# A change to a kernel

A Trainium2 kernel in raw Bass. Each change is traced through the code before it is run; then its result is given, and at the end why.

## The inputs

The reference program's inputs, by name, type and shape:

~~~text
x: float32 [4, 512, 128]
ctx_1024: float32 [4, 32, 128]
L0_attn_gate_w: float32 [128, 1, 7]
L0_attn_gate_b: float32 [128]
L0_attn_cand_w: float32 [128, 1, 7]
L0_attn_cand_b: float32 [128]
L0_attn_log_decay: float32 [128]
L0_attn_out_w: float32 [128, 128]
L0_attn_out_b: float32 [128]
L0_attn_norm_w: float32 [128]
L0_xattn_ln1_g: float32 [128]
L0_xattn_ln1_b: float32 [128]
L0_xattn_ln2_g: float32 [128]
L0_xattn_ln2_b: float32 [128]
L0_xattn_Wq: float32 [128, 1024]
L0_xattn_Wkv: float32 [128, 2048]
L0_xattn_Wo: float32 [1024, 128]
L0_ffn_Wq: float32 [128, 128]
L0_ffn_bq: float32 [128]
L0_ffn_Wk: float32 [128, 128]
L0_ffn_bk: float32 [128]
L0_ffn_Wv: float32 [128, 128]
L0_ffn_bv: float32 [128]
L0_ffn_Wo: float32 [128, 128]
L0_ffn_bo: float32 [128]
L0_ffn_router_w: float32 [128, 1]
L0_ffn_router_b: float32 [1]
L0_ffn_W1: float32 [4, 128, 512]
L0_ffn_b1: float32 [4, 512]
L0_ffn_W2: float32 [4, 512, 128]
L0_ffn_b2: float32 [4, 128]
L0_ffn_ln1_g: float32 [128]
L0_ffn_ln1_b: float32 [128]
L0_ffn_ln2_g: float32 [128]
L0_ffn_ln2_b: float32 [128]
L1_attn_norm1_w: float32 [128]
L1_attn_norm2_w: float32 [128]
L1_attn_conv_w: float32 [128, 4]
L1_attn_conv_b: float32 [128]
L1_attn_wq: float32 [128, 128]
L1_attn_wk: float32 [128, 128]
L1_attn_wv: float32 [128, 128]
L1_attn_wb: float32 [128, 16]
L1_attn_wa: float32 [128, 16]
L1_attn_wo: float32 [128, 128]
L1_attn_wg: float32 [128, 345]
L1_attn_wu: float32 [128, 345]
L1_attn_wd: float32 [345, 128]
L1_xattn_Wq: float32 [128, 128]
L1_xattn_bq: float32 [128]
L1_xattn_Wk: float32 [128, 128]
L1_xattn_bk: float32 [128]
L1_xattn_Wv: float32 [128, 128]
L1_xattn_bv: float32 [128]
L1_xattn_Wo: float32 [128, 128]
L1_xattn_bo: float32 [128]
L1_ffn_ln1_w: float32 [128]
L1_ffn_ln2_w: float32 [128]
L1_ffn_wqkv: float32 [192, 128]
L1_ffn_wo: float32 [128, 128]
L1_ffn_gate_w: float32 [8, 128]
L1_ffn_w13: float32 [8, 512, 128]
L1_ffn_w2: float32 [8, 128, 256]
~~~

## The kernel

This version passes the check below. Parts that the changes do not touch are left out, as marked.

~~~python
from contextlib import ExitStack
import numpy as np
import concourse.bass as bass
from concourse import mybir
ALU = mybir.AluOpType
ACT = mybir.ActivationFunctionType
AX = mybir.AxisListType
F32 = mybir.dt.float32
I32 = mybir.dt.int32
BF16 = mybir.dt.bfloat16
B, T, D = 4, 512, 128
H, HD = 16, 8
# ... lines 13 to 16 left out
UNITS = H * QB
E0, C0 = 4, 4
E1, C1 = 8, 2
FI, FC = 345, 3
FW = FI // FC
TAPS, CTAPS = 7, 4
PV_AT = 7
BL = 4
# ... lines 25 to 32 stand in the diff
QK_AT = (1, 3)
VEC = {}
for _n, _w in (("gate_w", 7), ("cand_w", 7), ("gate_b", 1), ("cand_b", 1), ("log_decay", 1), ("out_b", 1),
               ("norm_w", 1), ("x_ln1_g", 1), ("x_ln1_b", 1), ("x_ln2_g", 1), ("x_ln2_b", 1), ("f_bq", 1),
               ("f_bk", 1), ("f_bo", 1), ("router_b", 1), ("f_b1", 16), ("f_b2", 4), ("f_ln1_g", 1),
               ("f_ln1_b", 1), ("f_ln2_g", 1), ("f_ln2_b", 1), ("norm1_w", 1), ("norm2_w", 1), ("conv_w", 4),
               ("conv_b", 1), ("c_bq", 1), ("c_bk", 1), ("c_bv", 1), ("c_bo", 1), ("m_ln1_w", 1), ("m_ln2_w", 1),
               ("eps_attn", 1), ("eps5", 1), ("eps6", 1), ("four", 1), ("head_mask", 16), ("tie_rank", 32)):
    VEC[_n] = (sum(w for _, w in VEC.values()), _w)
NVEC = sum(w for _, w in VEC.values())
GROUPS = {
    "wA": (("out_w", 128), ("ident", 128), ("ones", 128)),
# ... lines 45 to 51 stand in the diff
           ("cos", 512), ("sin", 512), ("causal", 128), ("sel", 1024)),
    "wM1": (("w13", 4096), ("w2", 2048)),
}
def program(nc, xT, ctxT, vecs, groups, out, stages=6):
    ctx = ExitStack()
    with ctx:
        def sb(name, cols, dt=F32):
            return ctx.enter_context(nc.sbuf_tensor(name, [128, cols], dt))
        sem_of = {}
        def sem(name):
            if name not in sem_of:
                sem_of[name] = ctx.enter_context(nc.semaphore(name))
            return sem_of[name]
        vec = sb("vec", NVEC)
        x_cur = sb("x_cur", B * T).rearrange("p (b t) -> p b t", b=B)
        x_aux = sb("x_aux", B * T).rearrange("p (b t) -> p b t", b=B)
        cent = sb("cent", B * T).rearrange("p (b t) -> p b t", b=B)
        dev = sb("dev", B * T).rearrange("p (b t) -> p b t", b=B)
# ... lines 70 to 74 left out
        reg2 = sb("reg2", max(width["wM0"], width["wM1"]))
        place = {"wB": reg1, "wD": reg1, "wM0": reg2, "wM1": reg2}
        for g in ("wA", "wC", "wE", "wF"):
            place[g] = sb(g + "_sb", width[g])
        wt = {}
        for g, cols in GROUPS.items():
            at = 0
            for n, w in cols:
# ... lines 83 to 89 stand in the diff
            c = VEC[name][0] + i
            return vec[:, c:c + n]
        class Carve:
            def __init__(self):
                self.at = 0
            def __call__(self, cols):
                a = arena[:, self.at:self.at + cols]
# ... lines 97 to 100 left out
        class Norm:
            count = 0
# ... lines 103 to 108 left out
            def tmp(self, buf, n):
                _, _, w, slot = self.chunks[n]
                return buf[:, slot, 0:w]
            def pe(self, e):
                def mean(n):
                    src, _, w, slot = self.chunks[n]
                    e.wait_ge(*self.ready[n])
                    if self.first >= 1:
                        e.wait_ge(sem("norm_done"), self.first)
                    e.matmul(ps[:, slot, 0:w], ones, src, start=True, stop=True).then_inc(sem("norm_mean"), 1)
                def var(n):
                    src, _, w, slot = self.chunks[n]
                    if not self.mean and self.first >= 1:
                        e.wait_ge(sem("norm_done"), self.first)
                    e.wait_ge(sem("norm_sq"), self.first + n + 1)
# ... lines 124 to 131 left out
            def act(self, e):
                if self.other_table:
                    e.preload_act_table_set("natural_log_exp_and_others")
                for n, (src, _, w, slot) in enumerate(self.chunks):
                    e.wait_ge(sem("norm_var"), self.first + n + 1)
                    e.activation(self.tmp(dev, n), ps[:, 4 + slot, 0:w], ACT.Ln,
                                 bias=v(self.eps)).then_inc(sem("norm_ln"), 1)
                    e.wait_ge(sem("norm_ln"), self.first + n + 1)
                    e.activation(self.tmp(dev, n), self.tmp(dev, n), ACT.Exp, scale=-0.5).then_inc(sem("norm_dev"), 1)
# ... lines 141 to 143 left out
            def dve_squares(self, e):
                for n, (src, dst, w, slot) in enumerate(self.chunks):
                    c = src
                    if self.mean:
                        c = self.tmp(cent, n)
                        e.wait_ge(sem("norm_mean"), self.first_mean + n + 1)
                        e.tensor_tensor(c, src, ps[:, slot, 0:w], ALU.subtract).then_inc(sem("norm_cent"), 1)
# ... lines 151 to 153 left out
                    if self.first:
                        e.wait_ge(sem("norm_done"), self.first)
                    e.tensor_tensor(self.tmp(dev, n), c, c, ALU.mult).then_inc(sem("norm_sq"), 1)
            def dve_scale(self, e):
                for n, (src, dst, w, slot) in enumerate(self.chunks):
                    c = self.tmp(cent, n) if self.mean else src
                    e.wait_ge(sem("norm_dev"), self.first + n + 1)
                    if self.gain is None:
                        e.tensor_tensor(dst, c, self.tmp(dev, n), ALU.mult).then_inc(sem("norm_done"), 1)
# ... lines 163 to 165 left out
                    else:
# ... lines 167 to 170 left out
                        e.tensor_scalar(dst, self.tmp(cent, n), v(self.bias), None,
                                        ALU.add).then_inc(sem("norm_done"), 1)
            def done(self, n):
                return sem("norm_done"), self.first + n + 1
# ... lines 175 to 194 left out
        def link(e, ins):
            link_count[0] += 1
            ins.then_inc(sem("dve_link"), 1)
            e.wait_ge(sem("dve_link"), link_count[0])
# ... lines 199 to 218 left out
        n_ctx = make_norm([(ctx_in[:, :], ctx_ln[:, :], B * S, 3)], [(sem("load_ctx"), 16)], gain="x_ln1_g",
                          bias="x_ln1_b", other_table=True)
        def b1_dve(e):
# ... lines 222 to 226 left out
            for n, (acc, w, b0) in enumerate(((cand, "cand_w", 0), (gate, "gate_w", PB))):
                for k in range(TAPS):
# ... lines 229 to 231 left out
                    else:
                        e.wait_ge(sem(f"tap{n}"), k)
                        e.scalar_tensor_tensor(out=acc[:, b0:, :], in0=src, scalar=v(w, k), in1=acc[:, b0:, :],
                                               op0=ALU.mult, op1=ALU.add).then_inc(sem(f"tap{n}"), 1)
            n_ctx.dve_squares(e)
            e.wait_ge(sem("load_x"), 16)
            for b in range(B):
# ... lines 239 to 241 left out
                e.tensor_tensor_scan(hid[:, b, :], decay.to_broadcast([128, T]), gate[:, b, :], 0.0, ALU.mult,
                                     ALU.add).then_inc(sem("b1_scan"), 1)
            for b in range(B):
                e.wait_ge(sem("b1_proj"), b + 1)
                e.scalar_tensor_tensor(out=y1[:, b, :], in0=ps[:, b, :], scalar=v("out_b"), in1=x_cur[:, b, :],
                                       op0=ALU.add, op1=ALU.add).then_inc(sem("b1_y"), 1)
            n_ctx.dve_scale(e)
            link(e, e.tensor_copy(wt_bf[:, 0:128], ident))
        def b1_act(e):
            e.wait_ge(sem("load_vec"), 16)
            e.activation(decay, v("log_decay"), ACT.Exp).then_inc(sem("b1_decay"), 1)
            for b in range(B):
# ... lines 254 to 260 left out
                e.activation(cand[:, b, :], cand[:, b, :], ACT.Tanh, bias=v("cand_b")).then_inc(sem("b1_cand"), 1)
# ... lines 262 to 267 left out
        def b1_pe(e):
# ... lines 269 to 279 left out
            for b in range(B):
# ... lines 281 to 283 left out
                e.matmul(ps[:, b, :], wt["out_w"], hid[:, b, :], start=True, stop=True).then_inc(sem("b1_proj"), 1)
# ... lines 285 to 290 left out
        def residual(name, k, prev):
            def f(e):
                for b in range(B):
                    e.wait_ge(*prev.done(b))
                    e.tensor_tensor(x_aux[:, b, :], x_aux[:, b, :], x_cur[:, b, :], ALU.add).then_inc(sem(name), 1)
# ... lines 296 to 300 left out
        if stages >= 2:
# ... lines 302 to 359 left out
            def b2_pe(e):
# ... lines 361 to 363 left out
                def proj(what, n):
                    b, hp = divmod(n, 8)
                    e.wait_ge(*n_lat.done(b))
                    free7((what, n))
                    e.matmul(ps[:, 7, :], (Wq if what == "q" else Wkv)[:, hp * 128:hp * 128 + 128], x_aux[:, b, :],
                             start=True, stop=True).then_inc(sem("bank7_written"), 1)
# ... lines 370 to 480 left out
            def b2_act(e):
# ... lines 482 to 487 left out
                def exp(P, r):
# ... lines 489 to 492 left out
                    e.activation(prob_of(P, r).rearrange("p (a k) -> p a k", a=2), score_banks(r), ACT.Exp,
                                 bias=x_neg[:, at_:at_ + 1], accum_out=x_sums[:, at_:at_ + 1]).then_inc(sem("exp_done"), 1)
# ... lines 495 to 601 left out
        def narrow(nth, src, src_ready, dst, tag, load, wq, wk, wv, wo, bias_v=None, rope=None):
# ... lines 603 to 656 left out
            def pe(e):
# ... lines 658 to 667 left out
                def pv(n_):
# ... lines 669 to 675 left out
                    q0 = p * 128 if causal else 0
# ... lines 677 to 687 left out
                for step in range(STEPS):
# ... lines 689 to 704 left out
                    if 0 <= m < 16 * NG:
# ... lines 706 to 714 left out
                        q0 = k * 128 if causal else 0
# ... lines 716 to 747 left out
            def act(e):
# ... lines 749 to 751 left out
                for step in range(STEPS):
# ... lines 753 to 765 left out
                    if 0 <= m < 16 * NG:
# ... lines 767 to 769 left out
                        q0 = u // 4 * 128 if causal else 0
                        e.activation(p_t[:, m % 8, q0:T], ps[:, S1 + m % S2, q0:T], ACT.Exp).then_inc(exp_done, 1)
            def split(e, b, which):
                for step in range(4):
                    for w in which:
                        s_, base = (split_q, split_k)[w], 4 * b
# ... lines 776 to 790 left out
            def dve(e):
                def qk(b, j):
# ... lines 793 to 796 left out
                    bank = ps[:, 7 if b else 4 + j, :]
# ... lines 798 to 829 left out
                for step in range(STEPS):
# ... lines 831 to 856 left out
                    if G % 4 == 1 and G // 4 < B and u == 0:
# ... lines 858 to 864 left out
                        if bias_v:
                            bias = wt[bias_v].rearrange("p (h d) -> p h d", h=H).unsqueeze(1).to_broadcast(
# ... lines 867 to 872 left out
            def pool(e):
# ... lines 874 to 879 left out
                def split_max(G):
# ... lines 881 to 887 left out
                    e.tensor_tensor(m_rest, m_t, pad[:, 0], ALU.subtract).then_inc(m_split, 1)
# ... lines 889 to 891 left out
                    e.tensor_tensor(pad[:, 2], m_rest, pad[:, 1], ALU.subtract).then_inc(m_split, 1)
                def combine(g):
# ... lines 894 to 896 left out
                    e.tensor_tensor(comb[:, :, 8 * (g % 4):8 * (g % 4) + 8], turned[:, g % 2, :, 0:HD],
                                    rs.unsqueeze(2).to_broadcast([128, 16, HD]), ALU.mult).then_inc(comb_done, 1)
# ... lines 899 to 911 left out
            def sp(e):
                for b in range(B):
# ... lines 914 to 927 left out
                    if b == 0:
                        e.wait_ge(ones_set, nth + 1)
                        for a in range(2):
                            e.dma_start(k_pack[a][ROWS:ROWS + 3, :, :],
                                        ones_row.unsqueeze(1).to_broadcast([3, H, T])).then_inc(ones_rows, 16)
# ... lines 933 to 938 left out
        if stages >= 3:
# ... lines 940 to 949 left out
            NI = E0 * C0
            def moe_pe(e):
                e.wait_ge(sem("load_wM0"), 16)
                def route(b):
                    e.wait_ge(*n3.done(b))
                    if b == 0:
                        e.wait_ge(*n3.done(3))
# ... lines 957 to 979 left out
            def moe_act(e):
                for n in range(B * NI):
# ... lines 982 to 984 left out
                    e.activation(act_r[:, n % 4, :], ps[:, n % 4, :], ACT.Relu,
                                 bias=v("f_b1", n % NI)).then_inc(sem("relu_done"), 1)
# ... lines 987 to 1029 left out
            def moe_sp(e):
                e.wait_ge(sem("b2_out"), B)
                e.dma_start(reg1[:, 0:width["wD"]], groups["wD"]).then_inc(sem("load_wD"), 16)
                if stages >= 4:
                    e.wait_ge(sem("b4_out"), OUT_OPS * (NCB - 1))
                    e.wait_ge(sem("b4_last_out"), OUT_OPS)
                else:
                    e.wait_ge(sem("moe_down"), B * NI)
                e.dma_start(reg2[:, 0:width["wM1"]], groups["wM1"]).then_inc(sem("load_wM1"), 16)
# ... lines 1039 to 1049 left out
        def gated(tag, per, rows, src, src_done, w_gate, w_up, w_down, act_r, weight=None, load=None, weight_ready=None,
                  extra=None):
            s_up, s_silu, s_prod, s_down = (sem(f"{tag}_{x}") for x in ("up", "silu", "prod", "down"))
# ... lines 1053 to 1110 left out
                        e.tensor_tensor(act_r[:, n % 4, :], act_r[:, n % 4, :], weight(b, i),
                                        ALU.mult).then_inc(s_in, 1)
            pe_steps.append(pe)
            act_steps.append(act)
            dve_steps.append(dve)
            if weight:
                pool_steps.append(pool)
# ... lines 1118 to 1143 stand in the diff
            halves = (slice(0, 2), slice(2, 4))
            scan, state, carry = ([sem(f"b4_{x}{a}") for a in range(2)] for x in ("scan", "state", "carry"))
            n = make_norm([(x_cur[:, b, :], xp[:, b, PADW:], T, b) for b in range(B)],
# ... lines 1147 to 1198 stand in the diff
                    e.wait_ge(*n4.done(b))
                for k in range(CTAPS):
                    if k == 0:
                        i = e.tensor_scalar(x_aux[:, :, :], xp[:, :, 0:T], v("conv_w"), None, ALU.mult)
                    else:
                        e.wait_ge(sem("b4_conv"), k)
# ... lines 1205 to 1271 stand in the diff
                            e.wait_ge(state[a], n_)
                        e.tensor_tensor(terms[:, slot, :, js, 0:HD],
                                        y4[:, n_, :, 0:HD].unsqueeze(2).to_broadcast([128, BL, 2, HD]),
                                        hist[:, n_, js, :].unsqueeze(1).to_broadcast([128, BL, 2, HD]),
                                        ALU.mult).then_inc(scan[a], 1)
                    for a, js in enumerate(halves):
                        e.wait_ge(scan[a], 3 * n_ + 1)
                        e.tensor_reduce(neg_delta[:, n_, :, js], terms[:, slot, :, js, :], AX.X,
                                        ALU.add).then_inc(scan[a], 1)
                    for a, js in enumerate(halves):
                        e.wait_ge(scan[a], 3 * n_ + 2)
                        e.tensor_tensor(rank1[:, n_ % 2, js, :, 0:BL],
                                        neg_delta[:, n_, :, js].rearrange("p l j -> p j l").unsqueeze(2).to_broadcast(
                                            [128, 2, HD, BL]),
                                        k4[:, n_, :, :].rearrange("p l d -> p d l").unsqueeze(1).to_broadcast(
                                            [128, 2, HD, BL]), ALU.mult).then_inc(scan[a], 1)
                    for a, js in enumerate(halves):
                        e.wait_ge(scan[a], 3 * n_ + 3)
                        e.wait_ge(carry[a], n_ + 1)
                        e.tensor_reduce(hist[:, n_ + 1, js, :], rank1[:, n_ % 2, js, :, :], AX.X,
                                        ALU.add).then_inc(state[a], 1)
                e.wait_ge(sem("b4_out"), OUT_OPS * (NCB - 2))
                outputs(e, NCB - 1, sem("b4_last_out"), 0)
                for b in range(B):
                    e.wait_ge(sem("b4_mix"), b + 1)
                    e.tensor_tensor(x_aux[:, b, :], ps[:, b, :], x_cur[:, b, :], ALU.add).then_inc(sem("b4_h"), 1)
            def outputs(e, ch, s_, base):
                count = [base]
                def then(i):
                    count[0] += 1
                    i.then_inc(s_, 1)
                    e.wait_ge(s_, count[0])
                q4 = q_raw.rearrange("p (n i) d -> p n i d", i=BL)
# ... lines 1305 to 1313 left out
                then(e.tensor_tensor(flat[:, :, 0:2], flat[:, :, 0:2], flat[:, :, 2:4], ALU.add))
                out_ = o_all[:, ch * CB * BL * 4:(ch + 1) * CB * BL * 4]
                then(e.tensor_tensor(out_, flat[:, :, 0], flat[:, :, 1], ALU.add))
                o4 = out_.rearrange("p (n i j) -> p n i j", i=BL, j=4)
                own = prod_o[ch % 2][:, 0:CB * BL * 4].rearrange("p (n i j) -> p n i j", i=BL, j=4)
                for s2 in range(BL):
                    then(e.tensor_tensor(own[:, :, s2:, :], neg_delta[:, blks, :BL - s2, :],
# ... lines 1321 to 1358 stand in the diff
                    for i in range(BL):
                        o = e.tensor_copy(terms[:, ch % 2 * CB:(ch % 2 + 1) * CB, i, :, HD],
# ... lines 1361 to 1373 stand in the diff
                    if ch + 2 < NCB:
# ... lines 1375 to 1381 stand in the diff
                    else:
                        e.wait_ge(sem("b4_last_out"), OUT_OPS)
                    cols_ = slice(ch * CB * BL, (ch + 1) * CB * BL)
                    for b in range(B):
                        for j in range(4):
                            i = e.matmul(ps[:, b, cols_], wt["o_s"][:, (b * 4 + j) * 128:(b * 4 + j + 1) * 128],
                                         o_tok[:, cols_, j], start=(j == 0), stop=(j == 3))
# ... lines 1389 to 1409 left out
        if stages >= 5:
# ... lines 1411 to 1421 left out
            def b5_pe(e):
                e.wait_ge(sem("load_wE"), 16)
                e.wait_ge(*fin5.done(B - 1))
                e.wait_ge(sem("load_ctx"), 16)
                e.matmul(ps[:, 4, 0:B * S], wt["c_Wk"], ctx_in[:, :], start=True, stop=True).then_inc(sem("b5_proj"), 1)
# ... lines 1427 to 1431 left out
                for b in range(B):
                    e.matmul(ps[:, b, :], wt["c_Wq"], x_cur[:, b, :], start=True, stop=True).then_inc(sem("b5_proj"), 1)
# ... lines 1434 to 1469 left out
            def b5_act(e):
                for b in range(B):
                    e.wait_ge(sem("b5_proj"), 3 + b)
                    e.activation(qc[:, b, :], ps[:, b, :], ACT.Identity, bias=v("c_bq")).then_inc(sem("b5_exp"), 1)
                for n_ in range(N5 + 3):
                    if n_ < N5:
                        e.wait_ge(sem("b5_shift"), n_ + 1)
                        e.activation(pc[:, n_ % 4, :, :], pc[:, n_ % 4, :, :], ACT.Exp).then_inc(sem("b5_exp"), 1)
# ... lines 1478 to 1485 left out
            def b5_dve(e):
# ... lines 1487 to 1497 left out
                def heads(b):
# ... lines 1499 to 1501 left out
                    e.tensor_scalar(oc[:, b % 2, :], ps[:, 4 + b % 2, :], v("c_bv"), None,
                                    ALU.add).then_inc(sem("b5_heads"), 1)
                def total(b):
                    e.wait_ge(sem("b5_out"), b + 1)
                    e.scalar_tensor_tensor(out=x_aux[:, b, :], in0=ps[:, 6 + b % 2, :], scalar=v("c_bo"),
                                           in1=x_cur[:, b, :], op0=ALU.add, op1=ALU.add).then_inc(sem("b5_sum"), 1)
                hs = lambda x: x.unsqueeze(2).to_broadcast([128, H, S])
                for n_ in range(N5 + 8):
                    if n_ < N5:
# ... lines 1511 to 1516 left out
                        e.tensor_tensor(pc[:, a, :, :], score, hs(st5[:, 0, a, :]),
                                        ALU.subtract).then_inc(sem("b5_shift"), 1)
# ... lines 1519 to 1541 left out
        if stages >= 6:
# ... lines 1543 to 1579 left out
            def r_exp(e, b):
                e.wait_ge(sem("r_shift"), b + 1)
                e.activation(r8[0], r8[0], ACT.Exp).then_inc(sem("r_exp"), 1)
            def r_wide(e, b, ex):
# ... lines 1584 to 1587 left out
                e.copy(wide_w[:, b % 2, ex, :], ps[:, 6 + ex % 2, :]).then_inc(sem("r_wide"), 1)
            def top2_a(e, b):
# ... lines 1590 to 1594 left out
                e.tensor_tensor(pr, lg, bc(r1[0]), ALU.subtract).then_inc(sem("r_shift"), 1)
# ... lines 1596 to 1686 left out
        def store(e):
            for b in range(B):
                e.wait_ge(*final.done(b))
# ... lines 1690 to 1694 left out
        def _(eng):
# ... lines 1696 to 1698 left out
        def _(eng):
# ... lines 1700 to 1702 left out
        def _(eng):
# ... lines 1704 to 1706 left out
        def _(eng):
# ... lines 1708 to 1710 left out
        def _(eng):
# ... lines 1712 to 1721 left out
def layouts(i):
    f = np.float32
    one = lambda a: np.asarray(a).reshape(-1, 1)
    vec = {
# ... lines 1726 to 1743 left out
        "tie_rank": np.tile(np.arange(E1, 0, -1).astype(f), (128, 4)),
    }
    for n, (_, w) in VEC.items():
        assert vec[n].shape == (128, w), (n, vec[n].shape)
    tr = np.transpose
    qkv = i["L1_ffn_wqkv"]
    group = np.repeat(np.arange(4), 4)
    mk = qkv[128:160].reshape(4, 8, 128)[group].reshape(128, 128)
    mv = qkv[160:192].reshape(4, 8, 128)[group].reshape(128, 128)
    swap = lambda w: w.reshape(16, 2, 4, 128)[:, ::-1].reshape(128, 128)
    inv = (1.0 / f(10000.0) ** (np.arange(0, HD, 2, dtype=f) / f(HD))).astype(f)
    ang = np.arange(T, dtype=f)[:, None] * inv[None, :]
# ... lines 1756 to 1763 stand in the diff
    wd = np.zeros((128, 3, 128), f)
    wd[:FW] = tr(i["L1_attn_wd"].reshape(3, FW, 128), (1, 0, 2))
    vm = (np.arange(128)[:, None, None] // 32 + 4 * np.arange(4)[None, :, None]
          == np.arange(128)[None, None, :] // 8).astype(f).reshape(128, 512)
    causal = np.where(np.arange(128)[None, :] > np.arange(128)[:, None], f(NEG), f(0))
    sel = np.zeros((128, 8, 128), f)
    for ex in range(8):
        sel[ex:24:8, ex] = 1.0
    mats = {
        "out_w": tr(i["L0_attn_out_w"]), "ident": np.eye(128, dtype=f), "ones": np.full((128, 128), 1.0 / D, f),
        "Wq": i["L0_xattn_Wq"], "Wkv": i["L0_xattn_Wkv"],
        "Wo": tr(i["L0_xattn_Wo"].reshape(8, 128, 128), (1, 0, 2)).reshape(128, 1024),
        "f_Wq": by_dim(i["L0_ffn_Wq"], 1), "f_Wk": by_dim(i["L0_ffn_Wk"], 1), "f_Wv": i["L0_ffn_Wv"],
        "f_bv": np.repeat(i["L0_ffn_bv"].reshape(1, 128), 128, 0),
# ... lines 1778 to 1786 stand in the diff
        "m_q": by_dim(tr(qkv[:128]), 1), "m_qr": by_dim(tr(swap(qkv[:128])), 1), "m_k": by_dim(tr(mk), 1),
        "m_kr": by_dim(tr(swap(mk)), 1), "m_v": tr(mv), "m_wo": group_rows(tr(i["L1_ffn_wo"])), "m_gate": tr(i["L1_ffn_gate_w"]),
        "cos": by_dim(cosT, 0), "sin": by_dim(sinT, 0), "causal": causal, "sel": sel.reshape(128, 1024),
        "w13": tr(i["L1_ffn_w13"], (2, 0, 1)).reshape(128, 4096),
        "w2": tr(i["L1_ffn_w2"].reshape(8, 128, 2, 128), (3, 0, 2, 1)).reshape(128, 2048),
    }
    arrays = {"xT": feature_major(i["x"]), "ctxT": feature_major(i["ctx_1024"]).reshape(128, B * S),
              "vecs": np.concatenate([vec[n] for n in VEC], 1)}
    for g, cols in GROUPS.items():
# ... lines 1796 to 1809 left out
~~~

## The check

Each version is built for the chip and then run in the instruction-level simulator with its race detector on. The run must end, and the outputs must be finite and agree with the reference within bounds. A version can fail by a data race, a semaphore race, a deadlock, NaN or inf, wrong values, a read of memory that it has not written, or a refusal by the build. The simulator fills memory that was never written with NaN and refuses most reads of bytes that still belong to an earlier tile. The race detector takes semaphore waits and drains, with what follows from them, as order. Queue order serves between TensorE's matmuls and transposes, except in the row-tile case below; on another engine it does not order a compute instruction's write after an earlier compute instruction's read, whatever the distance. It also counts as data races, when nothing orders them, two engines on one PSUM bank and 32-partition quadrant, reads included; two matmuls from different row tiles of one tiling mode into one bank and quadrant; and two Pool instructions in which different Q7 cores both read or both write the same 16 partitions, the cores being counted from each operand's start partition. A wait on an engine's compute instruction covers its earlier compute instructions. Most reads of SBUF or PSUM bytes last written under another tensor's name are refused, padding included.

## Change 1, to the kernel above

~~~diff
--- before.py
+++ after.py
@@ -25,8 +25,7 @@
 NB = T // BL
 CB = 16
 NCB = NB // CB
-QK_OPS = 19
-OUT_OPS = 5 + 2 * BL
+OUT_OPS = 4 + 2 * BL
 NEG = -1.0e30
 TURN_AT = 3
 PV_PARTS = ((), (), (), (), (), (0,), (1, 2), (3, 4))
@@ -45,7 +44,8 @@
     "wB": (("Wq", 1024), ("Wkv", 2048), ("Wo", 1024)),
     "wC": (("f_Wq", 128), ("f_Wk", 128), ("f_Wv", 128), ("f_bv", 128), ("f_Wo", 128), ("router", 128)),
     "wM0": (("W1", 2048), ("W2", 2048)),
-    "wD": (("q_s", 256), ("k_s", 256), ("v_s", 128), ("b_s", 32), ("a_s", 32), ("o_s", 2048), ("wg", FI),
+    "wD": (("g_wq", 128), ("g_wk", 128), ("g_wv", 128), ("g_wb", 128), ("g_wa", 128), ("pick_k", 256), ("pick_v", 128),
+           ("head_one", 128), ("head_pick", 32), ("o_s", 2048), ("wg", FI),
            ("wu", FI), ("wd", 384)),
     "wE": (("c_Wq", 128), ("c_Wk", 128), ("c_Wv", 128), ("c_Wo", 128), ("v_mask", 512)),
     "wF": (("m_q", 128), ("m_qr", 128), ("m_k", 128), ("m_kr", 128), ("m_v", 128), ("m_wo", 128), ("m_gate", 8),
@@ -83,7 +83,7 @@
                 wt[n] = place[g][:, at:at + w]
                 at += w
         wt_bf = sb("wt_bf", 256, BF16)
-        arena_cols = 28928
+        arena_cols = 28288
         arena = sb("arena", arena_cols)
         ps = ctx.enter_context(nc.psum_tensor("ps", [128, 8, 512], F32))
         def v(name, i=0, n=1):
@@ -1118,26 +1118,31 @@
         if stages >= 4:
             c = Carve()
             o_all = cent.rearrange("p b t -> p (b t)")
-            q_raw = c(T * HD).rearrange("p (t d) -> p t d", d=HD)
-            k_hat = c(T * HD).rearrange("p (t d) -> p t d", d=HD)
             y_flat = c(T * 12)
+            k_end_flat, q_raw_flat = c(T * HD), c(T * HD)
+            hist_flat = c((NB + 1) * 32)
+            terms_flat = c(2 * CB * 144)
+            rank1 = c(2 * 32 * (BL + 1)).rearrange("p (a j d l) -> p a j d l", a=2, j=4, l=BL + 1)
+            gamma = c(NB)
+            g_k, g_q = c(B * T), c(B * T)
             y = y_flat.rearrange("p (t w) -> p t w", w=12)
-            hist_flat = c((NB + 1) * 32)
+            k_end, q_raw = (x.rearrange("p (t d) -> p t d", d=HD) for x in (k_end_flat, q_raw_flat))
             hist = hist_flat.rearrange("p (n j d) -> p n j d", j=4, d=HD)
-            terms_flat = c(2 * CB * 144)
             terms = terms_flat.rearrange("p (c n i j d) -> p (c n) i j d", c=2, n=CB, i=BL, j=4)
-            alpha, beta, gamma, to_end, t_one, t_two = (c(T) for _ in range(6))
-            rank1 = c(2 * 32 * (BL + 1)).rearrange("p (a j d l) -> p a j d l", a=2, j=4, l=BL + 1)
-            k_sq = terms_flat[:, 0:T * HD].rearrange("p (t d) -> p t d", d=HD)
-            prod_k = terms_flat
-            q_sq = hist_flat[:, 0:T * HD].rearrange("p (t d) -> p t d", d=HD)
-            kk_dot = hist_flat[:, 0:3 * T].rearrange("p (s n i) -> p s n i", s=3, i=BL)
             xp = y_flat[:, 0:B * (T + CTAPS - 1)].rearrange("p (b t) -> p b t", b=B)
-            qk_dot = x_aux.rearrange("p s (n i) -> p s n i", i=BL)
-            prod_q = {1: reg2[:, 0:3072], 0: reg2[:, 0:4096], 2: reg2[:, 4096:6144], 3: o_all[:, 0:1024]}
+            xa_flat = x_aux.rearrange("p b t -> p (b t)")
+            qk_dot = xa_flat.rearrange("p (s n i) -> p s n i", s=BL, i=BL)
+            M = B * NB
+            g_alpha, g_beta = hist_flat[:, 0:BL * M], hist_flat[:, BL * M:2 * BL * M]
+            g_z, g_tmp = terms_flat[:, 0:BL * M], terms_flat[:, BL * M:BL * M + M]
+            g_pk, k_sq = y_flat[:, 0:6 * M], y_flat[:, 6 * M:10 * M]
+            r_k, r_q = q_raw_flat[:, 0:B * T], q_raw_flat[:, B * T:2 * B * T]
+            q_sq, g_to_end = k_end_flat[:, 0:B * T], k_end_flat[:, B * T:2 * B * T]
+            g_w, g_u, g_ke = (reg2[:, a * B * T:(a + 1) * B * T] for a in range(3))
+            g_gamma, g_gq = o_all, dev.rearrange("p b t -> p (b t)")
+            g_pq = (xa_flat, o_all[:, 0:3 * M], hist_flat[:, BL * M:BL * M + 2 * M], o_all[:, 3 * M:4 * M])
             OC = CB * BL * 32
             prod_o = [reg2[:, a * OC:(a + 1) * OC] for a in range(2)]
-            r_k, r_q, coef = dev[:, 0, :], dev[:, 1, :], dev[:, 2, :]
             neg_delta = reg2[:, T * HD:T * (HD + 4)].rearrange("p (n i j) -> p n i j", i=BL, j=4)
             o_tok = o_all.rearrange("p (t j) -> p t j", j=4)
             PADW = CTAPS - 1
@@ -1147,52 +1152,125 @@
                           [final.done(b) for b in range(B)], gain="norm1_w", eps="eps6", mean=False)
             add_norm(n)
             n4 = n
-            cols = [("a_s", 0), ("b_s", 0)] + [("k_s", d) for d in range(8)] + [("q_s", d) for d in range(8)] \
-                + [("v_s", j) for j in range(4)]
+            PAIR0 = (None, 0, 3, 5)
+            GAMMA, KE, WW, UU, QK, GQ = 0, 1, 9, 17, 21, 25
+            PICKS = 33
+            READY = {x: n_ + 1 for n_, x in enumerate(("gamma", "ke", "gq", "w", "u", "q0", "q1", "q2", "q3"))}
+            def by_i(x):
+                return x.rearrange("p (i m) -> p i m", i=BL)
+            def split_i(x):
+                return x.rearrange("p (i b n) -> p i b n", i=BL, b=B)
+            def tokens_by_i(x):
+                return x.rearrange("p b (n i) -> p i b n", i=BL)
             def b4_pe(e):
                 e.wait_ge(sem("load_wD"), 16)
                 e.wait_ge(sem("b4_xc"), 1)
-                for g, (w, d) in enumerate(cols):
-                    if 8 <= g < 10:
-                        e.wait_ge(sem("b4_act_read"), g - 7)
-                    elif 10 <= g < 18:
-                        e.wait_ge(sem("b4_dve_read"), g - 9)
-                    elif g >= 18:
-                        e.wait_ge(sem("b4_act_read"), g - 15)
+                def proj(w, bank, b):
+                    e.matmul(ps[:, bank, :], wt[w], x_aux[:, b, :], start=True, stop=True).then_inc(sem("b4_proj"), 1)
+                for b in range(B):
+                    proj("g_wa", b, b)
+                for b in range(B):
+                    proj("g_wb", 4 + b, b)
+                e.wait_ge(sem("b4_act_read"), 1)
+                for b in range(B):
+                    proj("g_wk", b, b)
+                e.wait_ge(sem("b4_act_read"), 2)
+                for b in range(B):
+                    e.wait_ge(sem("b4_square"), b + 1)
+                    e.matmul(ps[:, 4 + b, :], wt["head_one"], k_sq[:, b * T:b * T + T], start=True,
+                             stop=True).then_inc(sem("b4_sum"), 1)
+                for b in range(B):
+                    e.wait_ge(sem("b4_ln"), b + 1)
+                    proj("g_wv", 4 + b, b)
+                for b in range(B):
+                    e.wait_ge(sem("b4_khat"), b + 1)
+                    proj("g_wq", b, b)
+                e.wait_ge(sem("b4_dve_read"), 1)
+                for b in range(B):
+                    e.wait_ge(sem("b4_square"), B + b + 1)
+                    e.matmul(ps[:, 4 + b, :], wt["head_one"], q_sq[:, b * T:b * T + T], start=True,
+                             stop=True).then_inc(sem("b4_sum"), 1)
+                e.wait_ge(sem("b4_dve_read"), 2)
+                e.wait_ge(sem("b4_ln"), 2 * B)
+                for s_ in range(1, BL):
+                    e.wait_ge(sem("b4_prod"), s_)
+                    for x in range(PAIR0[s_], PAIR0[s_] + BL - s_):
+                        e.matmul(ps[:, x, :], wt["head_one"], g_pk[:, x * M:x * M + M], start=True,
+                                 stop=True).then_inc(sem("b4_dot"), 1)
+                def pick(g, matrix, source):
+                    if g >= 2:
+                        e.wait_ge(sem("b4_picked"), g - 1)
                     for b in range(B):
-                        i = e.matmul(ps[32 * b:32 * b + 32, g % 8, :], wt[w][:, d * 32:d * 32 + 32], x_aux[:, b, :],
-                                     start=True, stop=True)
-                    i.then_inc(sem("b4_proj"), 1)
+                        rhs = source(b)
+                        cols_ = rhs.shape[1] if len(rhs.shape) == 2 else rhs.shape[1] * rhs.shape[2]
+                        i = e.matmul(ps[32 * b:32 * b + 32, 6 + g % 2, 0:cols_], matrix, rhs, start=True, stop=True)
+                    i.then_inc(sem("b4_pick"), 1)
+                def whole(x):
+                    return lambda b: split_i(x)[:, :, b, :]
+                pick_k = [wt["pick_k"][:, d * 32:d * 32 + 32] for d in range(HD)]
+                pick_v = [wt["pick_v"][:, j * 32:j * 32 + 32] for j in range(4)]
+                e.wait_ge(sem("b4_ready"), READY["ke"])
+                pick(GAMMA, pick_k[0], lambda b: split_i(g_gamma)[:, BL - 1, b, :])
+                for d in range(HD):
+                    pick(KE + d, pick_k[d], whole(g_ke))
+                e.wait_ge(sem("b4_ready"), READY["w"])
+                for d in range(HD):
+                    pick(WW + d, pick_k[d], whole(g_w))
+                e.wait_ge(sem("b4_ready"), READY["u"])
+                for j in range(4):
+                    pick(UU + j, pick_v[j], whole(g_u))
+                for s_ in range(BL):
+                    e.wait_ge(sem("b4_ready"), READY[f"q{s_}"])
+                    view = g_pq[s_].rearrange("p (i b n) -> p i b n", i=BL - s_, b=B)
+                    pick(QK + s_, wt["head_pick"], lambda b: view[:, :, b, :])
+                for d in range(HD):
+                    pick(GQ + d, pick_k[d], whole(g_gq))
             def b4_act(e):
                 e.wait_ge(sem("b4_conv"), CTAPS)
                 e.activation(x_aux[:, :, :], x_aux[:, :, :], ACT.Silu, bias=v("conv_b")).then_inc(sem("b4_xc"), 1)
-                e.wait_ge(sem("b4_proj"), 1)
-                e.activation(alpha, ps[:, 0, :], ACT.Sigmoid, bias=v("four")).then_inc(sem("b4_act_read"), 1)
-                e.wait_ge(sem("b4_proj"), 2)
-                e.activation(beta, ps[:, 1, :], ACT.Sigmoid).then_inc(sem("b4_act_read"), 1)
+                e.wait_ge(sem("b4_proj"), B)
+                e.activation(split_i(g_alpha), tokens_by_i(ps[:, 0:B, :]), ACT.Sigmoid,
+                             bias=v("four")).then_inc(sem("b4_act_read"), 1)
+                e.wait_ge(sem("b4_proj"), 2 * B)
+                e.activation(split_i(g_beta), tokens_by_i(ps[:, B:2 * B, :]), ACT.Sigmoid).then_inc(sem("b4_act_read"), 1)
                 e.preload_act_table_set("natural_log_exp_and_others")
-                e.wait_ge(sem("b4_dve_read"), 8)
-                e.activation(k_sq, k_hat, ACT.Square).then_inc(sem("b4_square"), 1)
-                for g in range(10, 18):
-                    e.wait_ge(sem("b4_proj"), g + 1)
-                    e.copy(q_raw[:, :, g - 10], ps[:, g % 8, :]).then_inc(sem("b4_act_read"), 1)
-                for n_, r in enumerate((r_k, r_q)):
-                    if n_:
-                        e.wait_ge(sem("b4_act_read"), 10)
-                        e.activation(q_sq, q_raw, ACT.Square).then_inc(sem("b4_square"), 1)
-                    e.wait_ge(sem("b4_len"), n_ + 1)
-                    e.activation(r, r, ACT.Ln, bias=v("eps6")).then_inc(sem("b4_ln"), 1)
-                    e.wait_ge(sem("b4_ln"), n_ + 1)
-                    e.activation(r, r, ACT.Exp, scale=-0.5).then_inc(sem("b4_rlen"), 1)
+                for n_, (sq, r, first) in enumerate(((k_sq, r_k, 2 * B), (q_sq, r_q, 4 * B))):
+                    for b in range(B):
+                        e.wait_ge(sem("b4_proj"), first + b + 1)
+                        e.activation(sq[:, b * T:b * T + T], ps[:, b, :], ACT.Square).then_inc(sem("b4_square"), 1)
+                    for b in range(B):
+                        x, done = r[:, b * T:b * T + T], n_ * B + b + 1
+                        e.wait_ge(sem("b4_sum"), done)
+                        e.activation(x, ps[:, 4 + b, :], ACT.Ln, bias=v("eps6")).then_inc(sem("b4_ln"), 1)
+                        e.wait_ge(sem("b4_ln"), done)
+                        e.activation(x, x, ACT.Exp, scale=-0.5).then_inc(sem("b4_rlen"), 1)
+                def picked(g):
+                    bank = ps[:, 6 + g % 2, :]
+                    full = bank.rearrange("p (i n) -> p i n", i=BL)
+                    e.wait_ge(sem("b4_pick"), g + 1)
+                    if g == GAMMA:
+                        i = e.copy(gamma, bank[:, 0:NB])
+                    elif g < WW:
+                        i = e.copy(k_end[:, :, g - KE].rearrange("p (n i) -> p i n", i=BL), full)
+                    elif g < QK:
+                        i = e.copy(y[:, :, g - WW].rearrange("p (n i) -> p i n", i=BL), full)
+                    elif g < GQ:
+                        s_ = g - QK
+                        i = e.copy(qk_dot[:, s_, :, s_:].rearrange("p n i -> p i n"), full[:, 0:BL - s_, :])
+                    else:
+                        i = e.copy(q_raw[:, :, g - GQ].rearrange("p (n i) -> p i n", i=BL), full)
+                    i.then_inc(sem("b4_picked"), 1)
+                for g in range(QK):
+                    picked(g)
                 e.wait_ge(sem("b4_solved"), 1)
                 for n_ in range(NB):
                     for a, js in enumerate(halves):
                         if n_:
                             e.wait_ge(state[a], n_)
                         e.activation(rank1[:, n_ % 2, js, :, BL], hist[:, n_, js, :], ACT.Copy,
-                                     scale=gamma[:, BL * n_ + BL - 1:BL * n_ + BL]).then_inc(carry[a], 1)
-            def per_d(x, n_=HD):
-                return x.unsqueeze(2).to_broadcast([128, T, n_])
+                                     scale=gamma[:, n_:n_ + 1]).then_inc(carry[a], 1)
+                    if n_ < PICKS - QK:
+                        picked(QK + n_)
             def b4_dve(e):
                 link(e, e.memset(xp[:, :, 0:PADW], 0.0))
                 for b in range(B):
@@ -1205,67 +1283,76 @@
                         i = e.scalar_tensor_tensor(out=x_aux[:, :, :], in0=xp[:, :, k:k + T], scalar=v("conv_w", k),
                                                    in1=x_aux[:, :, :], op0=ALU.mult, op1=ALU.add)
                     i.then_inc(sem("b4_conv"), 1)
-                for g in range(2, 10):
-                    e.wait_ge(sem("b4_proj"), g + 1)
-                    e.tensor_copy(k_hat[:, :, g - 2], ps[:, g % 8, :]).then_inc(sem("b4_dve_read"), 1)
-                e.wait_ge(sem("b4_square"), 1)
-                e.tensor_reduce(r_k, k_sq, AX.X, ALU.add).then_inc(sem("b4_len"), 1)
+                a_, b_, g_, e_, z_ = (by_i(x) for x in (g_alpha, g_beta, g_gamma, g_to_end, g_z))
+                e.wait_ge(sem("b4_act_read"), 1)
+                link(e, e.tensor_copy(g_[:, 0, :], a_[:, 0, :]))
+                e.memset(e_[:, 3, :], -1.0)
+                link(e, e.tensor_scalar(e_[:, 2, :], a_[:, 3, :], -1.0, None, ALU.mult))
+                for i in range(1, BL):
+                    o = e.tensor_tensor(g_[:, i, :], g_[:, i - 1, :], a_[:, i, :], ALU.mult)
+                    if i == BL - 1:
+                        o.then_inc(sem("b4_ready"), 1)
+                        break
+                    e.tensor_tensor(e_[:, 2 - i, :], e_[:, 3 - i, :], a_[:, 3 - i, :], ALU.mult)
+                    link(e, o)
+                    link(e, e.nop())
+                for b in range(B):
+                    e.wait_ge(sem("b4_rlen"), b + 1)
+                    e.tensor_tensor(split_i(g_k)[:, :, b, :], tokens_by_i(ps[:, b:b + 1, :])[:, :, 0, :],
+                                    tokens_by_i(r_k[:, b * T:b * T + T].unsqueeze(1))[:, :, 0, :],
+                                    ALU.mult).then_inc(sem("b4_khat"), 1)
                 e.wait_ge(sem("b4_act_read"), 2)
-                blk = lambda x: x.rearrange("p (n i) -> p n i", i=BL)
-                a_, g_, e_, t1, t2, cf = (blk(x) for x in (alpha, gamma, to_end, t_one, t_two, coef))
-                link(e, e.tensor_copy(gamma, alpha))
-                for i in range(1, BL):
-                    link(e, e.tensor_tensor(g_[:, :, i], g_[:, :, i - 1], a_[:, :, i], ALU.mult))
-                e.tensor_tensor(t1[:, :, 1:], a_[:, :, 1:], a_[:, :, :BL - 1], ALU.mult).then_inc(sem("b4_decay"), 1)
-                e.wait_ge(sem("b4_decay"), 1)
-                link(e, e.tensor_tensor(t2[:, :, 2:], t1[:, :, 2:], a_[:, :, :BL - 2], ALU.mult))
-                e.memset(e_[:, :, 3], -1.0)
-                e.tensor_scalar(e_[:, :, 2], a_[:, :, 3], -1.0, None, ALU.mult)
-                e.tensor_scalar(e_[:, :, 1], t1[:, :, 3], -1.0, None, ALU.mult)
-                link(e, e.tensor_scalar(e_[:, :, 0], t2[:, :, 3], -1.0, None, ALU.mult))
-                for g in range(18, 22):
-                    e.wait_ge(sem("b4_proj"), g + 1)
-                    e.scalar_tensor_tensor(out=y[:, :, g - 10], in0=ps[:, g % 8, :], scalar=-1.0, in1=beta,
-                                           op0=ALU.mult, op1=ALU.mult).then_inc(sem("b4_dve_read"), 1)
-                e.wait_ge(sem("b4_rlen"), 1)
-                e.tensor_tensor(k_hat, k_hat, per_d(r_k), ALU.mult).then_inc(sem("b4_khat"), 1)
-                e.wait_ge(sem("b4_square"), 2)
-                link(e, e.tensor_reduce(r_q, q_sq, AX.X, ALU.add))
-                e.nop().then_inc(sem("b4_len"), 1)
-                e.wait_ge(sem("b4_dve_read"), 12)
-                e.wait_ge(sem("b4_khat"), 1)
-                k4, q4, y4 = (x.rearrange("p (n i) d -> p n i d", i=BL) for x in (k_hat, q_raw, y))
-                span = (None, a_, t1, t2)
-                def dots(red, out_, s_):
-                    view = red[:, 0:NB * (BL - s_) * HD].rearrange("p (n i d) -> p n i d", n=NB, d=HD)
-                    return e.tensor_reduce(out_[:, :, s_:], view, AX.X, ALU.add)
-                def spread(x, i0, i1, w):
-                    return x[:, :, i0:i1].unsqueeze(3).to_broadcast([128, NB, i1 - i0, w])
+                e.wait_ge(sem("b4_khat"), B)
+                link(e, e.tensor_tensor(g_z, g_k, g_beta, ALU.mult))
+                e.wait_ge(sem("b4_proj"), 4 * B)
+                e.scalar_tensor_tensor(out=split_i(g_u), in0=tokens_by_i(ps[:, B:2 * B, :]), scalar=-1.0,
+                                       in1=split_i(g_beta), op0=ALU.mult, op1=ALU.mult).then_inc(sem("b4_dve_read"), 1)
+                e.wait_ge(sem("b4_ready"), READY["gamma"])
+                link(e, e.tensor_tensor(g_w, g_z, g_gamma, ALU.mult))
                 for s_ in range(1, BL):
-                    view = prod_k[:, 0:NB * (BL - s_) * HD].rearrange("p (n i d) -> p n i d", n=NB, d=HD)
-                    link(e, e.tensor_tensor(view, k4[:, :, s_:, :], k4[:, :, :BL - s_, :], ALU.mult))
-                    link(e, dots(prod_k, kk_dot[:, s_ - 1], s_))
-                    link(e, e.tensor_tensor(kk_dot[:, s_ - 1, :, s_:], kk_dot[:, s_ - 1, :, s_:], span[s_][:, :, s_:],
-                                            ALU.mult))
-                    link(e, e.tensor_tensor(kk_dot[:, s_ - 1, :, s_:], kk_dot[:, s_ - 1, :, s_:],
-                                            blk(beta)[:, :, s_:], ALU.mult))
-                link(e, e.tensor_tensor(coef, gamma, beta, ALU.mult))
-                link(e, e.tensor_tensor(y[:, :, 0:HD], k_hat, per_d(coef), ALU.mult))
-                tmp12 = prod_k[:, 0:NB * 12].rearrange("p (n w) -> p n w", w=12)
-                for i in range(1, BL):
-                    for s_ in range(1, i + 1):
-                        c_ = kk_dot[:, s_ - 1, :, i].unsqueeze(2).to_broadcast([128, NB, 12])
-                        link(e, e.tensor_tensor(tmp12, y4[:, :, i - s_, :], c_, ALU.mult))
-                        link(e, e.tensor_tensor(y4[:, :, i, :], y4[:, :, i, :], tmp12, ALU.subtract))
+                    link(e, e.tensor_tensor(z_[:, s_:, :], z_[:, s_:, :], a_[:, 1:BL + 1 - s_, :], ALU.mult))
+                    w = (BL - s_) * M
+                    e.tensor_tensor(g_pk[:, PAIR0[s_] * M:PAIR0[s_] * M + w], g_z[:, s_ * M:], g_k[:, 0:w],
+                                    ALU.mult).then_inc(sem("b4_prod"), 1)
+                e.wait_ge(sem("b4_rlen"), 2 * B)
+                e.tensor_tensor(split_i(g_q), tokens_by_i(ps[:, 0:B, :]),
+                                tokens_by_i(r_q.rearrange("p (b t) -> p b t", b=B)), ALU.mult).then_inc(sem("b4_dve_read"), 1)
+                e.tensor_tensor(g_ke, g_k, g_to_end, ALU.mult).then_inc(sem("b4_ready"), 1)
+                e.wait_ge(sem("b4_dve_read"), 2)
+                e.tensor_tensor(g_gq, g_q, g_gamma, ALU.mult).then_inc(sem("b4_ready"), 1)
+                e.wait_ge(sem("b4_prod"), BL - 1)
+                for x in (g_w, g_u):
+                    x_ = by_i(x)
+                    for i in range(1, BL):
+                        for s_ in range(1, i + 1):
+                            pair = PAIR0[s_] + i - s_
+                            e.wait_ge(sem("b4_dot"), pair + 1)
+                            link(e, e.tensor_tensor(g_tmp, ps[:, pair, :], x_[:, i - s_, :], ALU.mult))
+                            o = e.tensor_tensor(x_[:, i, :], x_[:, i, :], g_tmp, ALU.subtract)
+                            if i == s_ == BL - 1:
+                                o.then_inc(sem("b4_ready"), 1)
+                                e.wait_ge(sem("b4_ready"), READY["w" if x is g_w else "u"])
+                            else:
+                                link(e, o)
+                for s_ in range(BL):
+                    w = (BL - s_) * M
+                    if s_:
+                        q_ = by_i(g_q)[:, s_:, :]
+                        link(e, e.tensor_tensor(q_, q_, a_[:, 1:BL + 1 - s_, :], ALU.mult))
+                    if s_ in (1, 3):
+                        e.wait_ge(sem("b4_picked"), GAMMA + 1)
+                    e.tensor_tensor(g_pq[s_], g_q[:, s_ * M:], g_k[:, 0:w], ALU.mult).then_inc(sem("b4_ready"), 1)
+                    e.wait_ge(sem("b4_ready"), READY[f"q{s_}"])
                 e.memset(hist[:, 0, :, :], 0.0).then_inc(sem("b4_solved"), 1)
-                e.wait_ge(sem("b4_qk"), 7)
-                link(e, e.tensor_tensor(k_hat, k_hat, per_d(to_end), ALU.mult))
                 e.wait_ge(sem("b4_solved"), 1)
-                e.wait_ge(sem("b4_qk"), QK_OPS)
+                e.wait_ge(sem("b4_picked"), QK)
+                k4, y4 = (x.rearrange("p (n i) d -> p n i d", i=BL) for x in (k_end, y))
                 for n_ in range(NB):
                     ch = n_ // CB
                     if n_ % CB == 0:
                         e.wait_ge(sem("b4_vset"), ch + 1)
+                    if n_ == 2 * CB:
+                        e.wait_ge(sem("b4_picked"), PICKS)
                     slot = n_ % (2 * CB)
                     for a, js in enumerate(halves):
                         if n_:
@@ -1321,38 +1408,7 @@
                                          qk_dot[:, s2, blks, s2:].unsqueeze(3).to_broadcast([128, CB, BL - s2, 4]),
                                          ALU.mult))
                     then(e.tensor_tensor(o4[:, :, s2:, :], o4[:, :, s2:, :], own[:, :, s2:, :], ALU.subtract))
-                then(e.tensor_tensor(out_.rearrange("p (t j) -> p t j", j=4), out_.rearrange("p (t j) -> p t j", j=4),
-                                     r_q[:, ch * CB * BL:(ch + 1) * CB * BL].unsqueeze(2).to_broadcast(
-                                         [128, CB * BL, 4]), ALU.mult))
             def b4_pool(e):
-                k4, q4 = (x.rearrange("p (n i) d -> p n i d", i=BL) for x in (k_hat, q_raw))
-                spans = [x.rearrange("p (n i) -> p n i", i=BL) for x in (alpha, alpha, t_one, t_two)]
-                count = [0]
-                def then(i, wait=True):
-                    count[0] += 1
-                    i.then_inc(sem("b4_qk"), 1)
-                    if wait:
-                        e.wait_ge(sem("b4_qk"), count[0])
-                def view(s_):
-                    return prod_q[s_][:, 0:NB * (BL - s_) * HD].rearrange("p (n i d) -> p n i d", n=NB, d=HD)
-                def product(s_):
-                    then(e.tensor_tensor(view(s_), q4[:, :, s_:, :], k4[:, :, :BL - s_, :], ALU.mult))
-                def dots(s_):
-                    x = view(s_)
-                    then(e.tensor_tensor(x[:, :, :, 0:4], x[:, :, :, 0:4], x[:, :, :, 4:8], ALU.add))
-                    then(e.tensor_tensor(x[:, :, :, 0:2], x[:, :, :, 0:2], x[:, :, :, 2:4], ALU.add))
-                    then(e.tensor_tensor(qk_dot[:, s_, :, s_:], x[:, :, :, 0], x[:, :, :, 1], ALU.add))
-                e.wait_ge(sem("b4_khat"), 1)
-                e.wait_ge(sem("b4_act_read"), 10)
-                product(1)
-                dots(1)
-                for s_ in (0, 2, 3):
-                    product(s_)
-                for s_ in (2, 3, 0):
-                    dots(s_)
-                for s_ in (1, 2, 3):
-                    then(e.tensor_tensor(qk_dot[:, s_, :, s_:], qk_dot[:, s_, :, s_:], spans[s_][:, :, s_:], ALU.mult))
-                assert count[0] == QK_OPS
                 def vset(ch):
                     for a in range(2 if ch >= 2 else 0):
                         e.wait_ge(scan[a], 3 * CB * (ch - 1))
@@ -1361,13 +1417,10 @@
                                           y[:, ch * CB * BL + i:(ch + 1) * CB * BL:BL, HD:12])
                     o.then_inc(sem("b4_vset"), 1)
                 e.wait_ge(sem("b4_solved"), 1)
+                e.wait_ge(sem("b4_picked"), QK)
                 vset(0)
                 vset(1)
-                e.wait_ge(sem("b4_square"), 2)
-                e.tensor_tensor(q_raw, q_raw, gamma.unsqueeze(2).to_broadcast([128, T, HD]),
-                                ALU.mult).then_inc(sem("b4_qdecay"), 1)
-                e.wait_ge(sem("b4_qdecay"), 1)
-                e.wait_ge(sem("b4_rlen"), 2)
+                e.wait_ge(sem("b4_picked"), PICKS)
                 for ch in range(NCB - 1):
                     for a in range(2):
                         e.wait_ge(scan[a], 3 * CB * ch + 3 * CB)
@@ -1375,7 +1428,7 @@
                         vset(ch + 2)
                     outputs(e, ch, sem("b4_out"), OUT_OPS * ch)
             def b4_pe2(e):
-                e.wait_ge(sem("b4_dve_read"), 12)
+                e.wait_ge(sem("b4_ready"), READY["u"])
                 for ch in range(NCB):
                     if ch < NCB - 1:
                         e.wait_ge(sem("b4_out"), OUT_OPS * (ch + 1))
@@ -1756,8 +1809,10 @@
     cos, sin = np.cos(ang).astype(f), np.sin(ang).astype(f)
     cosT = np.tile(np.concatenate([cos, cos], 1).T, (16, 1))
     sinT = np.tile(np.concatenate([-sin, sin], 1).T, (16, 1))
-    ws = i["L1_attn_wq"], i["L1_attn_wk"]
-    dhv = lambda w: np.repeat(tr(w.reshape(128, 16, 8), (0, 2, 1)), 2, 2).reshape(128, 256)
+    row_h, row_d = np.arange(128)[:, None] // HD, np.arange(128)[:, None] % HD
+    col_h, col_half = np.arange(32)[None, :] // 2, np.arange(32)[None, :] % 2
+    pick_k = np.concatenate([(row_h == col_h) & (row_d == d) for d in range(HD)], 1).astype(f)
+    pick_v = np.concatenate([(row_h == col_h) & (row_d == 4 * col_half + j) for j in range(4)], 1).astype(f)
     o_s = np.zeros((4, 16, 2, 4, 4, 128), f)
     for b in range(4):
         o_s[b, :, :, b] = i["L1_attn_wo"].reshape(16, 2, 4, 128)
@@ -1778,9 +1833,10 @@
         "f_Wo": group_rows(i["L0_ffn_Wo"]), "router": np.repeat(i["L0_ffn_router_w"], 128, 1),
         "W1": tr(i["L0_ffn_W1"], (1, 0, 2)).reshape(128, 2048),
         "W2": tr(i["L0_ffn_W2"].reshape(16, 128, 128), (1, 0, 2)).reshape(128, 2048),
-        "q_s": dhv(ws[0]), "k_s": dhv(ws[1]),
-        "v_s": tr(i["L1_attn_wv"].reshape(128, 32, 4), (0, 2, 1)).reshape(128, 128),
-        "b_s": np.repeat(i["L1_attn_wb"], 2, 1), "a_s": np.repeat(i["L1_attn_wa"], 2, 1),
+        "g_wq": i["L1_attn_wq"], "g_wk": i["L1_attn_wk"], "g_wv": i["L1_attn_wv"],
+        "g_wb": np.repeat(i["L1_attn_wb"], HD, 1), "g_wa": np.repeat(i["L1_attn_wa"], HD, 1),
+        "pick_k": pick_k, "pick_v": pick_v, "head_one": (row_h == row_h.T).astype(f),
+        "head_pick": (row_h == col_h).astype(f),
         "o_s": o_s.reshape(128, 2048), "wg": i["L1_attn_wg"], "wu": i["L1_attn_wu"], "wd": wd.reshape(128, 384),
         "c_Wq": tr(i["L1_xattn_Wq"]), "c_Wk": tr(i["L1_xattn_Wk"]), "c_Wv": tr(i["L1_xattn_Wv"]),
         "c_Wo": tr(i["L1_xattn_Wo"]), "v_mask": vm,
~~~

### Trace

1. Hunks in order, with B=4, T=512, BL=4, NB=128, M=512, CB=16.
 - Constants: `QK_OPS` goes, and `OUT_OPS` falls from 13 to 12.
 - Group `wD` (reg1): new weights.
 - `arena_cols`: 28928 to 28288.
 - Stage 4 carve: `g_*` buffers alias hist, terms, y, k_end, reg2, cent, dev and x_aux.
 - `b4_pe`: `proj` on banks 0-7, head sums, dots on banks 0-5, `pick` on banks 6-7. Semaphores `b4_sum`, `b4_dot`, `b4_pick`, `b4_picked`, `b4_ready`, `b4_prod`.
 - `b4_act`: whole-bank sigmoids, squares, Ln/Exp, `picked`.
 - `b4_dve`: decay, k, z, w, u, q, solve, `g_pq`; scan waits.
 - `outputs`: r_q multiply removed. `b4_pool`: dot work removed. `b4_pe2`: new wait. `layouts`: new matrices.

2. Space. The new carve is y 6144, k_end and q_raw 8192, hist 4128, terms 4608, rank1 320, gamma 128, g_k and g_q 4096: 27616 columns, within 28288. `wD` goes from 3826 to 4306 columns and sets reg1 (wB is 3584), so +480 against -640 in the arena. Total SBUF shrinks. Carves of other stages are left out.

3. `outputs` count. The removed `then(...)` is one of 13, and `OUT_OPS = 4 + 2 * BL` = 12. Consistent.

4. PE and ACT, first half. `g_wa` fills banks 0-3 (`b4_proj` 1-4), `g_wb` banks 4-7 (5-8). ACT waits for 4, then 8, and reads four banks in one instruction. The Trainium skill's advanced-details page says one instruction may read several PSUM banks. `g_wk` into banks 0-3 waits `b4_act_read` 1; the head sums into banks 4-7 wait `b4_act_read` 2 and `b4_square` b+1. `g_wv` in bank 4+b waits `b4_ln` b+1. DVE reads bank b only after `b4_rlen` b+1, which follows ACT's square of it. `g_wq` in bank b waits `b4_khat` b+1. No two engines meet in a bank.

5. PE and ACT, second half. The q sums wait `b4_dve_read` 1, given by `g_u` after reading banks 4-7. ACT's q squares wait `b4_proj` 17 to 20. `g_q` waits `b4_rlen` 8. Dots wait `b4_dve_read` 2 and `b4_ln` 8, then `b4_prod` 1, 2, 3. Pairs are 0-2, 3-4, 5: banks 0-5, `b4_dot` 6 at the end. Could PE and DVE block each other? DVE's three products need no later PE work, so the chain advances.

6. Picks. `READY` is gamma 1, ke 2, gq 3, w 4, u 5, q0-q3 6-9; DVE increments in exactly that order. For g=2 the pick waits `b4_picked` 1, so bank 6 is emptied; for g=32 it waits 31, the copy of g=30 in the same bank. ACT does picks 0-20 before `b4_solved`, and 21-32 inside scan trips 0-11. DVE waits for 33 only at n_=32, and ACT's trips 0-11 need only `state` up to 11. No cycle.

7. Aliases. `g_pq[0]` is all of x_aux, and `qk_dot` is the same bytes. ACT writes `qk_dot[:, 0]` only after pick 21, the sole reader of `g_pq[0]`, is complete. `g_pq[2]` lies at hist columns 2048-3071, blocks 64-95; the scan reaches block 64 at n_=63, after the `PICKS` wait. `g_pq[1]` overwrites `g_gamma` behind `b4_picked` 1. `y` overwrites `g_pk` after picks, hence after all dots. `prod_o` and `o_all` are written by Pool behind `PICKS`. These close.

8. Decay block on DVE. For i=1 it issues g_1 as `o`, then `e_[:, 1, :] = e_[:, 2, :] * a_3..` style `e.tensor_tensor(e_[:, 2 - i, :], ...)` with no increment, then `link(e, o)` and `link(e, e.nop())`. The exact read is e_[2] times a_[2]. For i=2, `e_[:, 0, :]` reads `e_[:, 1, :]`. Does a wait cover that write? `link(e, o)` covers only `o`, issued before it; the second link rests on a nop. The Trainium skill's PSUM page says a nop is a sequencer instruction whose increment may fire before earlier work completes, and the vector page says queue order does not make a read after a write safe. Whether the check counts a nop as covering earlier instructions is not settled by the printed lines, so this is a possible race.

9. Values of the z chain. At s=1, z_i is multiplied by a_i for i=1..3; at s=2, z_2 by a_1 and z_3 by a_2; at s=3, z_3 by a_1. The products of decays are the right ones, provided each product reads z before the next multiplication.

10. Is that guarded? The loop is
 `link(e, e.tensor_tensor(z_[:, s_:, :], z_[:, s_:, :], a_[...], ALU.mult))`
 `e.tensor_tensor(g_pk[...], g_z[:, s_ * M:], g_k[:, 0:w], ALU.mult).then_inc(sem("b4_prod"), 1)`.
 Trip s=1: z columns 512-2047 are multiplied and waited for; the product reads g_z columns 512-2047 and raises `b4_prod` to 1. DVE does not wait on it.
 Trip s=2: the very next DVE instruction writes `z_[:, 2:, :]`, columns 1024-2047, which the s=1 product reads. Its `link` waits only after the write.
 Trip s=3: columns 1536-2047 are written while the s=2 product reads columns 1024-2047. Again no wait.

11. Can another wait supply the order? The PE waits on `b4_prod`, but DVE waits on nothing from PE between these trips. `e.wait_ge(sem("b4_prod"), BL - 1)` stands after the loop and after `g_gq`, too late. The `dve_link` wait in trip 1 belongs to the instruction before the product. By the check's statement, queue order on an engine other than TensorE does not order a write after an earlier read, whatever the distance. So the two accesses to g_z are unordered on every schedule.

12. Contrast with the q loop. `g_pq[s_]` reads g_q and the next trip multiplies `q_` in place, but there `e.wait_ge(sem("b4_ready"), READY[f"q{s_}"])` stands between. That pair closes; the z pair has no such line. The solve loop also closes: each `g_tmp` write and each subtraction is linked or waited for.

13. Layouts and operands. `head_one` is (128,128), `pick_k` (128,256), `pick_v` (128,128), `head_pick` (128,32), matching `wD`. Each DVE dot multiply takes one PSUM input, and `g_u`, `g_q` and khat do too, so the one-PSUM-input rule holds. Picks write quadrants 32b of one bank as column tiles, which the skill permits. Nothing printed is refused.

14. Weighing. The write of `z_` at s=2 against the unfinished read by the s=1 product is certain on every schedule under the check's rule; the e_ read behind a nop comes earlier in the program but depends on how the nop is treated. Both would be reported as data races. The arithmetic in queue order looks right and no deadlock appears. The forecast is a data race on DVE, in g_z at the latest.

Verdict before the run: it fails with a data race (chance of passing: 10 in 100).

### Result

The version failed with a data race.

~~~text
RaceCondition: Single-core race (core 0)
READ(arena) without proper synchronization with prior op WRITE(arena) which is DVE instruction #1340, but this READ is only synchronized with DVE instructions through #1339.
Prior Instruction I-16636 : DVE TensorTensor out=[dt.float32@arena_set+8704:[[28288, 128], [1, 512]]] in=[dt.float32@arena_set+9216:[[28288, 128], [1, 512]], dt.float32@arena_set+15360:[[28288, 128], [1, 512]]] op=AluOpType.mult 
Current Instruction I-16641 : DVE TensorTensor out=[dt.float32@arena_set+8192:[[28288, 128], [1, 512]]] in=[dt.float32@arena_set+8704:[[28288, 128], [1, 512]], dt.float32@arena_set+14848:[[28288, 128], [1, 512]]] op=AluOpType.mult 
~~~

## Trying a fix

Step 8 found it: #1340 (I-16636) writes `e_[:, 1, :]` at 8704, which I-16641 reads; the sync through #1339 is `link(e, o)`, and the nop adds nothing. The link belongs on the `e_` product. Step 10's `g_z` overwrite needs a `b4_prod` wait too.

~~~diff
--- before.py
+++ after.py
@@ -1294,7 +1294,5 @@
                         o.then_inc(sem("b4_ready"), 1)
                         break
-                    e.tensor_tensor(e_[:, 2 - i, :], e_[:, 3 - i, :], a_[:, 3 - i, :], ALU.mult)
-                    link(e, o)
-                    link(e, e.nop())
+                    link(e, e.tensor_tensor(e_[:, 2 - i, :], e_[:, 3 - i, :], a_[:, 3 - i, :], ALU.mult))
                 for b in range(B):
                     e.wait_ge(sem("b4_rlen"), b + 1)
@@ -1315,4 +1313,5 @@
                     e.tensor_tensor(g_pk[:, PAIR0[s_] * M:PAIR0[s_] * M + w], g_z[:, s_ * M:], g_k[:, 0:w],
                                     ALU.mult).then_inc(sem("b4_prod"), 1)
+                    e.wait_ge(sem("b4_prod"), s_)
                 e.wait_ge(sem("b4_rlen"), 2 * B)
                 e.tensor_tensor(split_i(g_q), tokens_by_i(ps[:, 0:B, :]),
~~~

The linked `e_` product follows `o`, so one wait covers both writes before the next trip. `link` counts itself, so no total shifts. Waiting for `b4_prod` at `s_` closes each `g_z` read before the next in-place write, and DVE waits only on its own increments, so no deadlock arises. Buffers keep their size. The remaining risk is a later fault among the many aliases, which the first race may have hidden. Chance of passing: 77 in 100.

The patched version passed the check.

The pass confirms that the linked `e_` product closes the reported pair; the patched version was not run on a chip. Both hunks ran together, so the need for the `g_z` wait follows from the check's rule and is not shown by a run. The patch cures the fault, but its wait after the third product is more than needed: nothing writes `g_z` between that product and `e.wait_ge(sem("b4_prod"), BL - 1)`, which already follows.

## Why change 1 failed

The deciding rule is in the Trainium skill's PSUM page: a nop's increment can fire before earlier engine work completes. Before the change `e_` was built from `a_`, `t1` and `t2`, each waited for, and the nop followed a `link`.

Whether a chip would suffer is unclear: the vector page measured stale same-engine reads, gone after one intervening DVE op, and here the i=2 `g_` multiply stands between.

The trace in hindsight. Step 8 found the exact pair, but left it "a possible race"; steps 10 and 11 carried the certainty with another pair, `g_z`. The result settles step 8's doubt about the nop. Step 2 has a wrong number: `"wB": (("Wq", 1024), ("Wkv", 2048), ("Wo", 1024))` is 4096 columns, not 3584. If reg1 is the wider of wB and wD, as the step takes it (the definition is left out), it grows by 210 columns (4096 to 4306), not 480. The conclusion that SBUF use shrinks still stands, and the failure does not rest on it.

The `g_z` overwrite follows from the check's rule on a write after an earlier read. The failing run stopped before showing it, and no run had that fault alone.

To carry over. When an instruction reads what an earlier one on the same engine wrote, check that a wait or an explicit drain between them covers the write: a wait for an increment on the producing instruction, or on a later instruction that the engine itself executes (as the patch's link on the `e_` product also covers `o`), does so, while a trailing nop's increment, with no such wait or drain before the nop, does not show that the engine work before it has finished.
